# A change to a kernel

A Trainium2 kernel in raw Bass. Each change is traced through the code before it is run; then its result is given, and at the end why.

## The inputs

The reference program's inputs, by name, type and shape:

~~~text
x: float32 [16, 128, 256]
ctx_2048: float32 [16, 128, 256]
mask_BxS2_bk0: bool [16, 128]
L0_attn_W_attn: float32 [256, 768]
L0_attn_b_attn: float32 [768]
L0_attn_W_proj: float32 [256, 256]
L0_attn_b_proj: float32 [256]
L0_ffn_gate_w: float32 [704, 256]
L0_ffn_up_w: float32 [704, 256]
L0_ffn_down_w: float32 [256, 704]
L0_ffn_gate_s: float32 [704]
L0_ffn_up_s: float32 [704]
L0_ffn_down_s: float32 [256]
L1_attn_w_qkv: float32 [768, 256]
L1_attn_b_qkv: float32 [768]
L1_attn_w_out: float32 [256, 256]
L1_attn_b_out: float32 [256]
L1_xattn_norm_w: float32 [256]
L1_xattn_wq: float32 [256, 256]
L1_xattn_wk: float32 [256, 256]
L1_xattn_wv: float32 [256, 256]
L1_xattn_wo: float32 [256, 256]
L1_xattn_wg: float32 [256, 256]
L1_ffn_weight: float32 [256, 256]
L1_ffn_lora_A: float32 [8, 16, 256]
L1_ffn_lora_B: float32 [8, 256, 16]
L1_ffn_router_w: float32 [8, 256]
~~~

## The kernel

This version passes the check below. Parts that the changes do not touch are left out, as marked.

~~~python
import numpy as np
import concourse.bass as bass
from concourse import mybir
from contextlib import ExitStack
f32, bf16, u8, u32 = mybir.dt.float32, mybir.dt.bfloat16, mybir.dt.uint8, mybir.dt.uint32
ACT = mybir.ActivationFunctionType
ALU = mybir.AluOpType
AX = mybir.AxisListType
B, T, D = 16, 128, 256
U = 4
NIT = B // U
KT = D // 128
H0, HX0, H1 = 32, 8, 16
INTER, FT = 704, 6
E, R = 8, 16
MW = D + E * R + E
NEG = -1e30
LN_EPS, RMS_EPS = 1e-5, 1e-6
SLOPE = 2.0 ** (-8.0 / H0)
SCALE0, SCALEX = float(8) ** -0.5, 0.25
HD0, HD1 = 8, 16
K0 = 9 * HD0
K1 = 6 * HD1
STAGES = ["ctxT", "l0_xT", "l0_qk", "l0_r", "l0_c", "l0_ld", "l0_S", "l0_mx", "l0_P", "l0_n", "l0_o", "l0_ln",
# ... lines 25 to 29 left out
def in_order():
    order = []
    for s in STAGES:
        if s in ("m_a", "m_b"):
            continue
        if s == "m_o":
            for u in range(0, U, 2):
                order += [(g, v) for g in ("m_a", "m_b", "m_o") for v in (u, u + 1)]
            continue
        order += [(s, u) for u in range(U)]
    return order
ORDER = in_order()
SLOTS = {"sc": 2, "pr": 2, "o": 2, "p": 3}
TAKES = {
# ... lines 44 to 49 left out
def first_use():
    at, total = {}, {}
    for ring, takes in TAKES.items():
        n = 0
        for stage, u in ORDER:
            at[ring, stage, u] = n
            n += takes.get(stage, 0)
        assert n % SLOTS[ring] == 0
        total[ring] = n
    return at, total
RING_AT, RING_TOTAL = first_use()
X_USE = {"l0": 1, "x0": 2, "f": 3, "l1": 4, "c": 5}
SPLIT_USE = {"l0": 1, "x0": 2, "l1": 3, "c": 4}
MAX_USE = {"l0": 1, "x0": 2, "c": 3}
NORM_USE = {"l0": 1, "x0": 2, "f": 3, "l1": 4, "c_rms": 5, "c": 6, "m": 7}
LOADS_UP_TO = {"l0": 5, "x0": 11, "l1": 17, "c": 23}
VEC_STEPS = 144
def decoder_kernel(nc, t, out):
    ctx = ExitStack()
    with ctx:
        def sb(name, shape, dt=f32):
            return ctx.enter_context(nc.sbuf_tensor(name, shape, dt))
        def sem(name):
            return ctx.enter_context(nc.semaphore(name))
        def per_u(name):
            return [sem(f"{name}{u}") for u in range(U)]
        w_qk0, w_v0, w_p0 = sb("w_qk0", [128, KT, 512]), sb("w_v0", [128, KT, D]), sb("w_p0", [128, KT, D])
        w_gu, w_dn = sb("w_gu", [128, KT, 2 * FT * 128]), sb("w_dn", [128, FT, D])
        w_qk1, w_v1, w_o1 = sb("w_qk1", [128, KT, 512]), sb("w_v1", [128, KT, D]), sb("w_o1", [128, KT, D])
        w_qkc, w_vgc, w_oc = sb("w_qkc", [128, KT, 512]), sb("w_vgc", [128, KT, 512]), sb("w_oc", [128, KT, D])
        w_m, w_b = sb("w_m", [128, KT, MW]), sb("w_b", [128, D])
        b_qk0, b_qk1 = sb("b_qk0", [128, 4]), sb("b_qk1", [128, 4])
        bc_v0, bc_p0, bc_v1, bc_o1 = (sb(n, [128, D]) for n in ("bc_v0", "bc_p0", "bc_v1", "bc_o1"))
        norm_w = sb("norm_w", [128, KT])
        ident, identb = sb("ident", [128, 128]), sb("identb", [128, 128], bf16)
        decay = sb("decay", [128, H1, 128])
        causal_kq, alibi_qk = sb("causal_kq", [128, 128], bf16), sb("alibi_qk", [128, 128], bf16)
        key_bias, iota8 = sb("key_bias", [128, 1]), sb("iota8", [128, E])
        ones8, ones16 = sb("ones8", [128, 4, 32]), sb("ones16", [128, 2, 32])
        ones_row, minus_half = sb("ones_row", [1, 128], bf16), sb("minus_half", [128, 1])
        xc = [sb(f"xc{u}", [128, 2 * D]) for u in range(U)]
        ct = [sb(f"ct{u}", [128, KT, 128]) for u in range(U)]
        xt = [sb(f"xt{u}", [128, KT, 128]) for u in range(U)]
        qf = [sb(f"qf{u}", [128, 512]) for u in range(U)]
        pt = [sb(f"pt{u}", [128, 3, 512], bf16) for u in range(U)]
        sq = [sb(f"sq{u}", [128, 4096], bf16) for u in range(U)]
        sk = [sb(f"sk{u}", [128, 4096], bf16) for u in range(U)]
        v0 = [sb(f"v0{u}", [128, H0, 32]) for u in range(U)]
        vb = [sb(f"vb{u}", [128, H1, 32]) for u in range(U)]
        yb = [sb(f"yb{u}", [128, D]) for u in range(U)]
        nm = [sb(f"nm{u}", [128, H0]) for u in range(U)]
        st = [sb(f"st{u}", [128, 40]) for u in range(U)]
        ix = [sb(f"ix{u}", [128, 8], u32) for u in range(U)]
        mk8 = [sb(f"mk8{u}", [128, 1], u8) for u in range(U)]
        mr8 = [sb(f"mr8{u}", [1, 128], u8) for u in range(U)]
        mk = [sb(f"mk{u}", [128, 1]) for u in range(U)]
        mr = [sb(f"mr{u}", [1, 128], bf16) for u in range(U)]
        pb = sb("pb", [128, SLOTS["p"], 1024])
        sc = ctx.enter_context(nc.psum_tensor("sc", [128, 2, 1024], f32))
        pr = ctx.enter_context(nc.psum_tensor("pr", [128, 2, 512], f32))
        ob = ctx.enter_context(nc.psum_tensor("ob", [128, 2, 512], f32))
        scratch = [nc.dram_tensor(f"scratch{u}", (2 * 3 * 128 * 256,), bf16, kind="Internal").ap() for u in range(U)]
        ring_full = {r: [sem(f"{r}_full{i}") for i in range(n)] for r, n in SLOTS.items()}
        ring_free = {r: [sem(f"{r}_free{i}") for i in range(n)] for r, n in SLOTS.items()}
        w_loaded, scales_loaded, w_scaled = sem("w_loaded"), sem("scales_loaded"), sem("w_scaled")
        pads_zero, ones_set, keys_ones = sem("pads_zero"), sem("ones_set"), sem("keys_ones")
        vec_held, sp_held = sem("vec_held"), sem("sp_held")
        in_loaded, out_stored = per_u("in_loaded"), per_u("out_stored")
        x_ready, xn_ready = per_u("x_ready"), per_u("xn_ready")
        pa_ready, r_ready = per_u("pa_ready"), per_u("r_ready")
        pb_ready, parts_ready = per_u("pb_ready"), per_u("parts_ready")
        parts_stored, stack_loaded = per_u("parts_stored"), per_u("stack_loaded")
        ct_ready = per_u("ct_ready")
        mh_ready, max_loaded = per_u("mh_ready"), per_u("max_loaded")
        var_ready, rstd_ready, xb_ready = per_u("var_ready"), per_u("rstd_ready"), per_u("xb_ready")
        tanh_ready, mask_ready = per_u("tanh_ready"), per_u("mask_ready")
        gap_ready, egap_ready, axw_ready, axt_ready = per_u("gap_ready"), per_u("egap_ready"), per_u("axw_ready"), per_u("axt_ready")
        expert_ready, o_ready, vec_step = per_u("expert_ready"), per_u("o_ready"), sem("vec_step")
        weights = [(w_qk0, "w_qk0"), (w_v0, "w_v0"), (w_p0, "w_p0"), (w_gu, "w_gu"), (w_dn, "w_dn"), (w_qk1, "w_qk1"),
                   (w_v1, "w_v1"), (w_o1, "w_o1"), (w_qkc, "w_qkc"), (w_vgc, "w_vgc"), (w_oc, "w_oc"), (w_m, "w_m")]
        plain = [(w_b, "w_b"), (b_qk0, "b_qk0"), (b_qk1, "b_qk1"), (ident, "ident"), (identb, "identb"), (decay, "decay"),
                 (causal_kq, "causal_kq"), (alibi_qk, "alibi_qk"), (key_bias, "key_bias"), (iota8, "iota8"),
                 (ones8, "ones8"), (ones16, "ones16"), (norm_w, "norm_w")]
        spread = [(bc_v0, "b_v0"), (bc_p0, "b_p0"), (bc_v1, "b_v1"), (bc_o1, "b_o1")]
        N_SCALED = 2 + 4 * KT + FT + 1 + 2 * KT
        N_W = 16 * (len(weights) + len(plain) + len(spread))
        bc_gs, bc_us, bc_ds = pb[:, 0, 0:FT * 128], pb[:, 1, 0:FT * 128], pb[:, 2, 0:D]
        def ffn_space(u):
            return qf[u][:, :], pt[u][:, :, :].rearrange("p a n -> p (a n)").bitcast(f32)[:, 0:D]
        def on_all(name, n):
            return bass.AP(t[name].tensor, 0, [[0, 128], [1, n]])
        def flat(tensor, u_offset, *dims):
            return bass.AP(tensor, u_offset, [list(d) for d in dims])
        def pads(tensor, blocks, per, width):
            return bass.AP(tensor, 0, [[blocks * per * 32, 128], [per * 32, blocks], [32 + width, per], [1, width]])
        def at_slot(ring, stage, u, k=0):
            n = RING_AT[ring, stage, u] + k
            return n % SLOTS[ring], n // SLOTS[ring]
        def wait_full(eng, it, ring, stage, u, k=0):
            slot, before = at_slot(ring, stage, u, k)
            eng.wait_ge(ring_full[ring][slot], it * (RING_TOTAL[ring] // SLOTS[ring]) + (before + 1))
            return slot
        def wait_free(eng, it, ring, stage, u, k=0):
            slot, before = at_slot(ring, stage, u, k)
            eng.wait_ge(ring_free[ring][slot], it * (RING_TOTAL[ring] // SLOTS[ring]) + (before + 1))
            return slot
        def wait_attended(eng, it, stage, u):
            p, before = at_slot("p", stage, u, TAKES["p"][stage] - 1)
            eng.wait_ge(ring_free["p"][p], it * (RING_TOTAL["p"] // SLOTS["p"]) + (before + 2))
            return at_slot("o", stage, u)[0]
        def wait_use(eng, it, semaphore, use, per_iteration, step=1):
            eng.wait_ge(semaphore, it * (per_iteration * step) + use * step)
        block = ctx.enter_context(nc.Block())
        @block.sync
        def _(sp):
            sp.dma_start(bc_gs[:, 0:INTER], on_all("gate_s", INTER)).then_inc(scales_loaded, 16)
            sp.dma_start(bc_us[:, 0:INTER], on_all("up_s", INTER)).then_inc(scales_loaded, 16)
            sp.dma_start(bc_ds, on_all("down_s", D)).then_inc(scales_loaded, 16)
            for dst, name in weights:
                sp.dma_start(dst[:, :, :], t[name].rearrange("(k p) n -> p k n", p=128)).then_inc(w_loaded, 16)
            for dst, name in plain:
                dims = "p a b -> p (a b)"
                d = dst[:, :, :].rearrange(dims) if len(dst.shape) == 3 else dst[:, :]
                s = t[name].rearrange(dims) if len(dst.shape) == 3 else t[name]
                sp.dma_start(d, s).then_inc(w_loaded, 16)
            for dst, name in spread:
                sp.dma_start(dst[:, :], on_all(name, D)).then_inc(w_loaded, 16)
            def store_parts(it, u, layer, hd):
                wait_use(sp, it, parts_ready[u], SPLIT_USE[layer], 4)
                row = 128 // hd * 256
                for c in range(3):
                    for side in range(2):
                        dst = flat(scratch[u].tensor, (3 * side + c) * hd * row, (256, 128 // hd), (row, hd), (1, 256))
                        sp.dma_start(dst, pt[u][:, c, 256 * side:256 * side + 256]).then_inc(parts_stored[u], 16)
            def load_stacks(it, u, layer):
                wait_use(sp, it, parts_stored[u], SPLIT_USE[layer], 4, 96)
                dram = scratch[u].tensor
                if layer == "l0":
                    row, keys = 4096, 3 * 8 * 4096
                    for c in range(3):
                        sp.dma_start(sq[u][24 * c:24 * c + 24, :], flat(dram, c * 8 * row, (0, 3), (row, 8), (1, row)))\
                          .then_inc(stack_loaded[u], 16)
                    sp.dma_start(sk[u][0:72, :], flat(dram, keys, (0, 3), (row, 24), (1, row))).then_inc(stack_loaded[u], 16)
                    sp.dma_start(sk[u][72:74, :], t["ones2"]).then_inc(stack_loaded[u], 16)
                    return
                row, part, keys = 2048, 16 * 2048, 3 * 16 * 2048
                for first, n, c in ((0, 3, 0), (48, 2, 1), (80, 1, 2)):
                    sp.dma_start(sq[u][first:first + 16 * n, 0:2048], flat(dram, c * part, (0, n), (row, 16), (1, row)))\
                      .then_inc(stack_loaded[u], 16)
                    sp.dma_start(sk[u][first:first + 16 * n, 0:2048], flat(dram, keys, (row, 16 * n), (1, row)))\
                      .then_inc(stack_loaded[u], 16)
            def load_max(it, u, layer, rows, first):
                slot, before = at_slot("pr", f"{layer}_mx", u)
                sp.wait_ge(ring_free["pr"][slot], it * (RING_TOTAL["pr"] // 2) + (before + 2))
                for j in range(2):
                    sp.dma_start(sq[u][first + j:first + j + 1, 0:rows * 128], pt[u][0:rows, j, 0:128])\
                      .then_inc(max_loaded[u], 16)
            with sp.Fori(0, NIT) as it:
                for u in range(U):
                    b = it * U + u
                    sp.dma_start(xc[u][:, 0:D], t["x"][b]).then_inc(in_loaded[u], 16)
                    sp.dma_start(xc[u][:, D:2 * D], t["ctx"][b]).then_inc(in_loaded[u], 16)
                    sp.dma_start(mk8[u][:, :], t["mask_col"][b]).then_inc(in_loaded[u], 16)
                    sp.dma_start(mr8[u][:, :], t["mask_row"][b]).then_inc(in_loaded[u], 16)
                for stage, u in ORDER:
                    if stage == "l0_c":
                        store_parts(it, u, "l0", HD0)
                    elif stage in ("x0_c", "l1_c", "c_c"):
                        store_parts(it, u, stage[:-2], HD1)
                    elif stage in ("l0_ld", "x0_ld", "l1_ld", "c_ld"):
                        load_stacks(it, u, stage[:-3])
                    elif stage == "l0_mx":
                        load_max(it, u, "l0", H0, K0)
                    elif stage in ("x0_mx", "c_mx"):
                        load_max(it, u, stage[:-3], 16, K1)
                    elif stage == "m_ln":
                        wait_use(sp, it, o_ready[u], 1, 1)
                        sp.dma_start(out[it * U + u], qf[u][:, 0:D]).then_inc(out_stored[u], 16)
                for u in range(U):
                    wait_use(sp, it, out_stored[u], 1, 1, 16)
                    sp.sem_inc(sp_held, 1)
        @block.gpsimd
        def _(pool):
            for u in range(U):
                nc.gpsimd.memset(v0[u][:, :, :], 0.0).then_inc(pads_zero, 1)
                nc.gpsimd.memset(vb[u][:, :, :], 0.0).then_inc(pads_zero, 1)
            nc.gpsimd.memset(ones_row[:, :], 1.0).then_inc(ones_set, 1)
            nc.gpsimd.memset(minus_half[:, :], -0.5).then_inc(ones_set, 1)
            pool.wait_ge(w_loaded, N_W)
            pool.wait_ge(ones_set, 2)
            def rstd(it, u, layer):
                wait_use(pool, it, var_ready[u], NORM_USE[layer], 7)
                nc.gpsimd.tensor_tensor(st[u][:, 11:12], st[u][:, 10:11], minus_half[:, :], ALU.pow).then_inc(rstd_ready[u], 1)
            with pool.Fori(0, NIT) as it:
                for stage, u in ORDER:
                    if stage == "l0_xT":
                        wait_use(pool, it, in_loaded[u], 4, 4, 16)
                        nc.gpsimd.tensor_tensor(yb[u][:, :], xc[u][:, 0:D], bc_p0[:, :], ALU.add).then_inc(xb_ready[u], 1)
                    elif stage == "l1_xT":
                        wait_use(pool, it, x_ready[u], X_USE["f"], 5)
                        nc.gpsimd.tensor_tensor(yb[u][:, :], xc[u][:, 0:D], bc_o1[:, :], ALU.add).then_inc(xb_ready[u], 1)
                    elif stage in ("l0_o", "f_o", "l1_o", "c_o", "m_o"):
                        rstd(it, u, stage[:-2])
                    elif stage == "x0_n":
                        rstd(it, u, "x0")
# ... lines 255 to 257 left out
        def _(act):
            act.wait_ge(w_loaded, N_W)
            act.wait_ge(pads_zero, 2 * U)
            def transposed(it, u, stage, dst, ready):
                slot = wait_full(act, it, "pr", stage, u)
                src = pr[:, slot, 0:D].rearrange("p (k n) -> p k n", k=KT)
                nc.scalar.activation(dst[:, :, :], src, ACT.Copy).then_inc(ready, 1)
                return slot
            def second_part(it, u, layer):
                wait_use(act, it, r_ready[u], SPLIT_USE[layer], 4)
                nc.scalar.activation(pt[u][:, 1, :], qf[u][:, :], ACT.Copy).then_inc(pb_ready[u], 1)
            def max_high(it, u, layer, rows):
                slot = wait_full(act, it, "pr", f"{layer}_mx", u)
                nc.scalar.activation(pt[u][0:rows, 0, 0:128], pr[0:rows, slot, 0:128], ACT.Copy).then_inc(mh_ready[u], 1)
            def exps(it, u, layer, chunks, scale, bias):
                for c in range(chunks):
                    s = wait_full(act, it, "sc", f"{layer}_P", u, c)
                    p = wait_free(act, it, "p", f"{layer}_P", u, c)
                    nc.scalar.activation(pb[:, p, :], sc[:, s, :], ACT.Exp, bias=bias, scale=scale)\
                      .then_inc(ring_full["p"][p], 1)
            with act.Fori(0, NIT) as it:
                for stage, u in ORDER:
# ... lines 280 to 283 left out
                    elif stage in ("l0_xT", "f_xT", "l1_xT", "c_xT", "m_xT"):
                        slot = wait_full(act, it, "pr", stage, u)
                        src = pr[:, slot, 0:D].rearrange("p (k n) -> p k n", k=KT)
                        nc.scalar.activation(xt[u][:, :, :], src, ACT.Copy).then_inc(ring_free["pr"][slot], 1)
                    elif stage in ("l0_qk", "l1_qk"):
# ... lines 289 to 300 left out
                        nc.scalar.activation(yb[u][:, :], pr[:, slot, D:2 * D], ACT.Tanh, scale=0.5).then_inc(ring_free["pr"][slot], 1)
                    elif stage in ("l0_r", "x0_r", "l1_r", "c_r"):
                        second_part(it, u, stage[:-2])
                    elif stage == "l0_mx":
                        max_high(it, u, "l0", H0)
                    elif stage in ("x0_mx", "c_mx"):
                        max_high(it, u, stage[:-3], 16)
                    elif stage == "l0_P":
                        exps(it, u, "l0", 4, SCALE0, key_bias[:, 0:1])
                    elif stage == "x0_P":
                        exps(it, u, "x0", 4, SCALEX, 0.0)
                    elif stage == "c_P":
                        wait_use(act, it, mask_ready[u], 1, 1)
                        exps(it, u, "c", 2, SCALEX, mk[u][:, 0:1])
                    elif stage == "f_gu":
                        for c in range(2):
                            n = 512 if c == 0 else 256
                            s = wait_full(act, it, "sc", stage, u, c)
                            nc.scalar.activation(ffn_space(u)[c], sc[:, s, 0:n], ACT.Tanh, scale=0.5).then_inc(tanh_ready[u], 1)
                    elif stage == "l1_n":
                        slot = wait_attended(act, it, "l1_P", u)
                        src = ob[:, slot, 0:D].rearrange("p (k n) -> p k n", k=KT)
                        nc.scalar.activation(xt[u][:, :, :], src, ACT.Copy).then_inc(ring_free["o"][slot], 1)
                    elif stage == "m_a":
                        wait_use(act, it, gap_ready[u], 1, 1)
                        nc.scalar.activation(st[u][:, 20:21], st[u][:, 19:20], ACT.Exp).then_inc(egap_ready[u], 1)
                    elif stage == "m_b":
                        slot = wait_full(act, it, "pr", stage, u)
                        nc.scalar.activation(yb[u][:, 128:256], pr[:, slot, 0:128], ACT.Copy).then_inc(ring_free["pr"][slot], 1)
        @block.vector
        def _(dve):
            for r, n in SLOTS.items():
                for i in range(n):
                    dve.sem_inc(ring_free[r][i], 1)
            for u in range(U):
                nc.vector.memset(sk[u][96:98, :], 1.0).then_inc(keys_ones, 1)
            dve.wait_ge(w_loaded, N_W)
            dve.wait_ge(scales_loaded, 48)
            nc.vector.memset(pb[:, 0, INTER:FT * 128], 0.0).then_inc(w_scaled, 1)
            nc.vector.memset(pb[:, 1, INTER:FT * 128], 0.0).then_inc(w_scaled, 1)
            dve.wait_ge(w_scaled, 2)
            for k in range(KT):
                for first, tiles, scales, tile in ((0, 4, bc_gs, 0), (512, 4, bc_us, 0), (1024, 2, bc_gs, 4), (1280, 2, bc_us, 4)):
                    cols = w_gu[:, k, first:first + 128 * tiles]
                    nc.vector.tensor_tensor(cols, cols, scales[:, 128 * tile:128 * (tile + tiles)], ALU.mult).then_inc(w_scaled, 1)
            for j in range(FT):
                nc.vector.scalar_tensor_tensor(w_dn[:, j, :], w_dn[:, j, :], 0.5, bc_ds, ALU.mult, ALU.mult).then_inc(w_scaled, 1)
            nc.vector.tensor_scalar(w_oc[:, :, :], w_oc[:, :, :], 0.5, None, ALU.mult).then_inc(w_scaled, 1)
            for k in range(KT):
                for cols in (w_qkc[:, k, 0:D], w_vgc[:, k, D:2 * D]):
                    nc.vector.tensor_scalar(cols, cols, norm_w[:, k:k + 1], None, ALU.mult).then_inc(w_scaled, 1)
            dve.wait_ge(w_scaled, N_SCALED)
            dve.wait_ge(pads_zero, 2 * U)
            with dve.Fori(0, NIT) as it:
                steps = [0]
                def link(ins):
                    ins.then_inc(vec_step, 1)
                    steps[0] += 1
                    dve.wait_ge(vec_step, it * VEC_STEPS + steps[0])
                def link_alone(ins):
                    link(ins)
                    dve.sem_inc(vec_held, 1)
                def residual(it, u, layer, use):
                    wait_use(dve, it, pa_ready[u], use, 4)
                    nc.vector.tensor_tensor(qf[u][:, :], qf[u][:, :], pt[u][:, 0, :], ALU.subtract).then_inc(r_ready[u], 1)
                def third_part(it, u, layer):
                    wait_use(dve, it, pb_ready[u], SPLIT_USE[layer], 4)
                    nc.vector.tensor_tensor(pt[u][:, 2, :], qf[u][:, :], pt[u][:, 1, :], ALU.subtract).then_inc(parts_ready[u], 1)
                def statistics(u, src, eps):
                    link_alone(nc.vector.bn_stats(st[u][:, 0:6], src))
                    link(nc.vector.bn_aggr(st[u][:, 8:10], st[u][:, 0:6]))
                    nc.vector.tensor_scalar(st[u][:, 10:11], st[u][:, 9:10], eps, None, ALU.add).then_inc(var_ready[u], 1)
                def layer_norm(it, u, layer, dst, ready):
                    wait_use(dve, it, rstd_ready[u], NORM_USE[layer], 7)
                    nc.vector.tensor_scalar(dst, yb[u][:, :], st[u][:, 8:9], st[u][:, 11:12], ALU.subtract, ALU.mult)\
                      .then_inc(ready, 1)
                def maxima(it, u, layer, chunks):
                    for c in range(chunks):
                        s = wait_full(dve, it, "sc", f"{layer}_S", u, c)
                        if layer == "l0":
                            half, i0 = c // 2, 2 * (c % 2)
                            dst = nm[u][:, :].rearrange("p (t g i) -> p t i g", t=2, g=4)[:, half, i0:i0 + 2, :]
                            src = sc[:, s, :].rearrange("p (i g n) -> p i g n", i=2, g=4)
                        elif layer == "x0":
                            dst = nm[u][:, 4 * c:4 * c + 4]
                            src = sc[:, s, :].rearrange("p (a n) -> p a n", a=4)
                        else:
                            dst = nm[u][:, 8 * c:8 * c + 8]
                            src = sc[:, s, :].rearrange("p (a n) -> p a n", a=8)
                        ins = nc.vector.tensor_reduce(dst, src, AX.X, ALU.max, negate=True)
                        ins.then_inc(ring_free["sc"][s], 1)
                def max_low(it, u, layer, rows):
                    slot, _ = at_slot("pr", f"{layer}_mx", u)
                    wait_use(dve, it, mh_ready[u], MAX_USE[layer], 3)
                    nc.vector.tensor_tensor(pt[u][0:rows, 1, 0:128], pr[0:rows, slot, 0:128], pt[u][0:rows, 0, 0:128], ALU.subtract)\
                      .then_inc(ring_free["pr"][slot], 1)
                def add_residual(it, u, stage, x):
                    slot = wait_full(dve, it, "pr", stage, u)
                    ins = nc.vector.tensor_tensor(yb[u][:, :], pr[:, slot, 0:D], x, ALU.add)
                    ins.then_inc(ring_free["pr"][slot], 1)
                    slot, before = at_slot("pr", stage, u)
                    dve.wait_ge(ring_free["pr"][slot], it * (RING_TOTAL["pr"] // 2) + (before + 2))
                for stage, u in ORDER:
                    x = xc[u][:, 0:D]
                    if stage == "ctxT":
                        wait_use(dve, it, in_loaded[u], 4, 4, 16)
                        nc.vector.tensor_scalar(mr[u][:, :], mr8[u][:, :], -1.0, -NEG, ALU.add, ALU.mult).then_inc(mask_ready[u], 1)
                        nc.vector.tensor_scalar(mk[u][:, :], mk8[u][:, :], -1.0, -NEG, ALU.add, ALU.mult).then_inc(mask_ready[u], 1)
                    elif stage in ("l0_qk", "l1_qk"):
                        layer = stage[:-3]
                        b_qk, bc_v = (b_qk0, bc_v0) if layer == "l0" else (b_qk1, bc_v1)
                        slot = wait_full(dve, it, "pr", stage, u, 0)
                        src = pr[:, slot, :].rearrange("p (a n) -> p a n", a=4)
# ... lines 414 to 493 left out
                    elif stage == "l1_P":
                        for c in range(2):
                            s = wait_full(dve, it, "sc", stage, u, c)
                            p = wait_free(dve, it, "p", stage, u, c)
                            nc.vector.tensor_tensor(pb[:, p, :], sc[:, s, :], decay[:, 8 * c:8 * c + 8, :].rearrange("p h n -> p (h n)"), ALU.mult)\
                              .then_inc(ring_full["p"][p], 1)
                    elif stage == "m_a":
# ... lines 501 to 507 left out
                    elif stage == "m_b":
# ... lines 509 to 512 left out
                        link(nc.vector.tensor_tensor(st[u][:, 23:24], st[u][:, 22:23], st[u][:, 20:21], ALU.mult))
                        link(nc.vector.tensor_scalar(st[u][:, 0:8], iota8[:, :], st[u][:, 32:33], st[u][:, 22:23], ALU.is_equal, ALU.mult))
                        link(nc.vector.tensor_scalar(st[u][:, 24:32], iota8[:, :], st[u][:, 33:34], st[u][:, 23:24], ALU.is_equal, ALU.mult))
                        link(nc.vector.tensor_tensor(st[u][:, 0:8], st[u][:, 0:8], st[u][:, 24:32], ALU.add))
                        nc.vector.tensor_tensor(yb[u][:, 0:128].rearrange("p (e r) -> p e r", e=E),
# ... lines 518 to 529 left out
        def _(pe):
            pe.wait_ge(w_loaded, N_W)
            pe.wait_ge(w_scaled, N_SCALED)
            pe.wait_ge(ones_set, 2)
            pe.wait_ge(keys_ones, U)
            def transpose2(it, u, stage, src):
                slot = wait_free(pe, it, "pr", stage, u)
                for k in range(KT):
                    ins = nc.tensor.transpose(pr[:, slot, 128 * k:128 * k + 128], src[:, 128 * k:128 * k + 128], ident[:, :])
                ins.then_inc(ring_full["pr"][slot], 1)
            def project(it, u, stage, k, work):
                slot = wait_free(pe, it, "pr", stage, u, k)
                for cols, left, right, tiles in work:
                    for i in range(tiles):
                        ins = nc.tensor.matmul(pr[:, slot, cols], left(i), right(i), start=(i == 0), stop=(i == tiles - 1))
                ins.then_inc(ring_full["pr"][slot], 1)
            def qk_work(u, w):
                return [(slice(128 * a, 128 * a + 128), lambda i, a=a: w[:, i, 128 * a:128 * a + 128], lambda i: xt[u][:, i, :], KT)
                        for a in range(4)]
            def out_work(u, w, src, tiles=KT):
                return [(slice(0, D), lambda i: src[:, i, :], lambda i: w[:, i, :], tiles)]
            def head0(n):
                half, i, g = n // 16, n // 4 % 4, n % 4
                return (4 * half + g) * 4 + i
            def head1(n):
                half, i, g = n // 8, n // 4 % 2, n % 4
                return (4 * half + g) * 2 + i
            def scores0(it, u, stage, c, k, left, right, mask):
                s = wait_free(pe, it, "sc", stage, u, c)
                for j in range(2):
                    nc.tensor.matmul(sc[:, s, 512 * j:512 * j + 512], identb[:, :], mask[:, :].unsqueeze(1).broadcast_to([128, 4, 128]),
                                     start=True, stop=False, skip_group_check=True)
                for n in range(8):
                    h = head0(8 * c + n)
                    cols = slice(128 * h, 128 * h + 128)
                    ins = nc.tensor.matmul(sc[:, s, 128 * n:128 * n + 128], left[0:k, cols], right[0:k, cols],
                                           start=False, stop=(n % 4 == 3), skip_group_check=True)
                ins.then_inc(ring_full["sc"][s], 1)
            def scores_x(it, u, stage, c, k, left, right):
                s = wait_free(pe, it, "sc", stage, u, c)
                for n in range(2):
                    h = 2 * c + n if stage == "x0_S" else headx(2 * c + n)
                    for half in range(2):
                        a = 256 * h + 128 * half
                        ins = nc.tensor.matmul(sc[:, s, 512 * n + 256 * half:512 * n + 256 * half + 256], left[0:k, a:a + 128],
                                               right[0:k, 256 * h:256 * h + 256], start=True, stop=True)
                ins.then_inc(ring_full["sc"][s], 1)
            def headx(n):
                return 2 * (n % 4) + n // 4
            def scores1(it, u, stage, c, k, left, right, row=None):
                s = wait_free(pe, it, "sc", stage, u, c)
                if row is not None:
                    for j in range(2):
                        nc.tensor.matmul(sc[:, s, 512 * j:512 * j + 512], ones_row[:, :], row[:, :].unsqueeze(1).broadcast_to([1, 4, 128]),
                                         start=True, stop=False, skip_group_check=True)
                for n in range(8):
                    h = 8 * c + n if row is not None else head1(8 * c + n)
                    cols = slice(128 * h, 128 * h + 128)
                    ins = nc.tensor.matmul(sc[:, s, 128 * n:128 * n + 128], left[0:k, cols], right[0:k, cols],
                                           start=(row is None), stop=True, skip_group_check=True)
                ins.then_inc(ring_full["sc"][s], 1)
            def values(it, u, stage, c, chunks, todo):
# ... lines 592 to 594 left out
                for kind in range(2):
                    for g, src, cols, first, v, ones in todo:
                        w = v if kind == 0 else ones
                        if w is None:
                            continue
                        dst = cols if kind == 0 else slice(cols.start + D, cols.stop + D)
                        ins = nc.tensor.matmul(ob[32 * g:32 * g + 32, slot, dst], w, pb[:, p, src],
                                               start=(first and kind == 0), stop=True, skip_group_check=True)
                ins.then_inc(ring_free["p"][p], 1)
# ... lines 604 to 624 left out
            def attend(it, u, layer, chunks, scores):
                stage = f"{layer}_P"
                slot, before = at_slot("pr", "ctxT", u) if layer == "x0" else at_slot("pr", f"{layer}_qk", u, 1)
                pe.wait_ge(ring_free["pr"][slot], it * (RING_TOTAL["pr"] // 2) + (before + 2))
                for c in range(chunks + 1):
                    if c < chunks:
                        scores(c)
                    if c == 1:
                        wait_free(pe, it, "o", stage, u)
                    if c >= 1:
                        values(it, u, stage, c - 1, chunks, values_of(u, layer, c - 1))
            def xt_in(it, u, stage):
                slot, before = at_slot("pr", stage.split("_")[0] + "_xT", u)
                pe.wait_ge(ring_free["pr"][slot], it * (RING_TOTAL["pr"] // 2) + (before + 2))
            def stack_in(it, u, layer):
                pe.wait_ge(stack_loaded[u], it * (16 * 23) + 16 * LOADS_UP_TO[layer])
            with pe.Fori(0, NIT) as it:
                for stage, u in ORDER:
# ... lines 643 to 660 left out
                    elif stage == "c_qk":
                        xt_in(it, u, stage)
                        wait_use(pe, it, ct_ready[u], 1, 1)
                        q_and_k = qk_work(u, w_qkc)
                        q_and_k = q_and_k[:2] + [(cols, left, lambda i: ct[u][:, i, :], KT) for cols, left, _, _ in q_and_k[2:]]
                        project(it, u, stage, 0, q_and_k)
                        project(it, u, stage, 1, [(slice(0, D), lambda i: ct[u][:, i, :], lambda i: w_vgc[:, i, 0:D], KT),
                                                  (slice(D, 2 * D), lambda i: xt[u][:, i, :], lambda i: w_vgc[:, i, D:2 * D], KT)])
                    elif stage == "l0_S":
                        stack_in(it, u, "l0")
                        for c in range(4):
                            scores0(it, u, stage, c, K0, sq[u], sk[u], alibi_qk)
                    elif stage == "x0_S":
                        stack_in(it, u, "x0")
                        for c in range(4):
                            scores_x(it, u, stage, c, K1, sq[u], sk[u])
                    elif stage == "c_S":
                        stack_in(it, u, "c")
                        wait_use(pe, it, mask_ready[u], 1, 1, 2)
                        for c in range(2):
                            scores1(it, u, stage, c, K1, sq[u], sk[u], mr[u])
                    elif stage in ("l0_mx", "x0_mx", "c_mx"):
                        layer, rows = stage[:-3], H0 if stage == "l0_mx" else 16
# ... lines 684 to 687 left out
                        slot = wait_free(pe, it, "pr", stage, u)
                        nc.tensor.transpose(pr[0:rows, slot, 0:128], nm[u][:, 0:rows], ident[:, :]).then_inc(ring_full["pr"][slot], 1)
                    elif stage == "l0_P":
                        wait_use(pe, it, max_loaded[u], 1, 3, 32)
                        attend(it, u, "l0", 4, lambda c: scores0(it, u, stage, c, K0 + 2, sk[u], sq[u], causal_kq))
                    elif stage == "x0_P":
                        wait_use(pe, it, max_loaded[u], 2, 3, 32)
                        attend(it, u, "x0", 4, lambda c: scores_x(it, u, stage, c, K1 + 2, sk[u], sq[u]))
                    elif stage == "l1_P":
                        stack_in(it, u, "l1")
                        attend(it, u, "l1", 2, lambda c: scores1(it, u, stage, c, K1, sk[u], sq[u]))
                    elif stage == "c_P":
                        wait_use(pe, it, max_loaded[u], 3, 3, 32)
                        attend(it, u, "c", 2, lambda c: scores1(it, u, stage, c, K1 + 2, sk[u], sq[u]))
                    elif stage in ("l0_o", "l1_o", "c_o"):
                        layer = stage[:-2]
                        slot, before = at_slot("o", f"{layer}_P", u)
                        pe.wait_ge(ring_free["o"][slot], it * (RING_TOTAL["o"] // 2) + (before + 2))
                        project(it, u, stage, 0, out_work(u, {"l0": w_p0, "l1": w_o1, "c": w_oc}[layer], xt[u]))
                    elif stage == "f_gu":
                        xt_in(it, u, stage)
                        for c in range(2):
                            s = wait_free(pe, it, "sc", stage, u, c)
                            first, tiles = (0, 8) if c == 0 else (1024, 4)
                            for a in range(tiles):
                                for i in range(KT):
                                    ins = nc.tensor.matmul(sc[:, s, 128 * a:128 * a + 128], w_gu[:, i, first + 128 * a:first + 128 * a + 128],
                                                           xt[u][:, i, :], start=(i == 0), stop=(i == KT - 1))
                            ins.then_inc(ring_full["sc"][s], 1)
                    elif stage == "f_o":
                        for c in range(2):
                            s, before = at_slot("sc", "f_gu", u, c)
                            pe.wait_ge(ring_free["sc"][s], it * (RING_TOTAL["sc"] // 2) + (before + 2))
                        ht = sq[u][:, :].bitcast(f32)
                        slot = wait_free(pe, it, "pr", stage, u)
                        for j in range(FT):
                            ins = nc.tensor.matmul(pr[:, slot, 0:D], ht[:, 128 * j:128 * j + 128], w_dn[:, j, :], start=(j == 0), stop=(j == FT - 1))
                        ins.then_inc(ring_full["pr"][slot], 1)
                    elif stage == "m_a":
                        xt_in(it, u, stage)
                        s = wait_free(pe, it, "sc", stage, u)
                        for i in range(KT):
                            ins = nc.tensor.matmul(sc[:, s, 0:MW], xt[u][:, i, :], w_m[:, i, :], start=(i == 0), stop=(i == KT - 1), skip_group_check=True)
                        ins.then_inc(ring_full["sc"][s], 1)
                    elif stage == "m_b":
                        wait_use(pe, it, axw_ready[u], 1, 1)
                        slot = wait_free(pe, it, "pr", stage, u)
                        nc.tensor.transpose(pr[:, slot, 0:128], yb[u][:, 0:128], ident[:, :]).then_inc(ring_full["pr"][slot], 1)
                    elif stage == "m_o":
                        slot, before = at_slot("pr", "m_b", u)
                        pe.wait_ge(ring_free["pr"][slot], it * (RING_TOTAL["pr"] // 2) + (before + 2))
                        s, _ = at_slot("sc", "m_a", u)
                        nc.tensor.matmul(sc[:, s, 0:D], yb[u][:, 128:256], w_b[:, :], start=False, stop=True, skip_group_check=True)\
                          .then_inc(expert_ready[u], 1)
def layouts(a):
    import ml_dtypes
    bf = ml_dtypes.bfloat16
    def heads(hd):
        p = np.arange(128)
        return np.concatenate([(2 * (p // hd) + tile) * hd + p % hd for tile in range(2)])
    def tiled(v):
        return np.ascontiguousarray(v.reshape(-1, 128).T)
    p0, p1 = heads(HD0), heads(HD1)
    q0, k0 = p0, D + p0
    q1, k1 = p1, D + p1
    wa, ba = a["L0_attn_W_attn"], a["L0_attn_b_attn"]
    w1, b1 = a["L1_attn_w_qkv"].T, a["L1_attn_b_qkv"]
    wide = np.zeros((D, FT * 128 - INTER), np.float32)
    g, up = np.concatenate([a["L0_ffn_gate_w"].T, wide], 1), np.concatenate([a["L0_ffn_up_w"].T, wide], 1)
    down = np.concatenate([a["L0_ffn_down_w"].T, np.zeros((FT * 128 - INTER, D), np.float32)], 0)
    mask = a["mask_BxS2_bk0"]
    start = 2.0 ** (-2.0 ** (-(np.log2(H1) - 3)))
    slopes = np.array([start ** (i + 1) for i in range(H1)], np.float32)
    lam = np.exp(-slopes).astype(np.float32)
    i = np.arange(128)
    diff = (i[None, :] - i[:, None]).astype(np.float32)
    n = np.arange(H1)
    order = (4 * (n // 8) + n % 4) * 2 + n // 4 % 2
    decay = np.where(diff[:, None, :] >= 0, lam[order][None, :, None] ** np.maximum(diff, 0)[:, None, :], 0).astype(np.float32)
    causal = np.where(diff >= 0, 0.0, NEG)
    alibi = np.where(diff.T <= 0, NEG, 0.0)
    alibi = np.where(i[None, :] <= i[:, None], i[None, :] * (SLOPE / SCALE0), NEG)
    ones8, ones16 = np.zeros((128, 4, 32), np.float32), np.zeros((128, 2, 32), np.float32)
    for j in range(4):
        ones8[:, j, 8 * j:8 * j + 8] = 1
    for j in range(2):
        ones16[:, j, 16 * j:16 * j + 16] = 1
    return {
        "x": a["x"], "ctx": a["ctx_2048"], "mask_col": mask.reshape(B, 128, 1), "mask_row": mask.reshape(B, 1, 128),
        "w_qk0": wa[:, np.concatenate([q0, k0])], "w_v0": wa[:, 2 * D:], "w_p0": a["L0_attn_W_proj"],
        "b_qk0": tiled(ba[np.concatenate([q0, k0])]), "b_v0": ba[2 * D:], "b_p0": a["L0_attn_b_proj"],
        "w_gu": np.concatenate([g[:, :512], up[:, :512], g[:, 512:], up[:, 512:]], 1), "w_dn": down,
        "gate_s": a["L0_ffn_gate_s"], "up_s": a["L0_ffn_up_s"], "down_s": a["L0_ffn_down_s"],
        "w_qk1": w1[:, np.concatenate([q1, k1])], "w_v1": w1[:, 2 * D:], "w_o1": a["L1_attn_w_out"].T,
        "b_qk1": tiled(b1[np.concatenate([q1, k1])]), "b_v1": b1[2 * D:], "b_o1": a["L1_attn_b_out"],
        "norm_w": tiled(a["L1_xattn_norm_w"]),
        "w_qkc": np.concatenate([a["L1_xattn_wq"].T[:, p1], a["L1_xattn_wk"].T[:, p1]], 1),
        "w_vgc": np.concatenate([a["L1_xattn_wv"].T, a["L1_xattn_wg"].T], 1), "w_oc": a["L1_xattn_wo"].T,
        "w_m": np.concatenate([a["L1_ffn_weight"].T, a["L1_ffn_lora_A"].reshape(E * R, D).T, a["L1_ffn_router_w"].T], 1),
        "w_b": a["L1_ffn_lora_B"].transpose(0, 2, 1).reshape(E * R, D),
        "ident": np.eye(128, dtype=np.float32), "identb": np.eye(128).astype(bf), "decay": decay,
        "causal_kq": causal.astype(bf), "alibi_qk": alibi.astype(bf), "key_bias": (i * SLOPE).astype(np.float32).reshape(128, 1),
        "iota8": np.tile(np.arange(E, dtype=np.float32), (128, 1)), "ones8": ones8, "ones16": ones16,
        "ones2": np.ones((2, 4096), bf),
    }
def kernel(**inputs):
    import concourse.bacc as bacc
    from concourse.bass_utils import run_bass_kernel_spmd
    nc = bacc.Bacc("TRN2", target_bir_lowering=False, num_devices=1)
    arrays, t = {}, {}
    for name, a in layouts({k: np.asarray(v) for k, v in inputs.items()}).items():
        a = np.ascontiguousarray(a)
        arrays[f"in_{name}"] = a
        t[name] = nc.dram_tensor(f"in_{name}", a.shape, mybir.dt.from_np(a.dtype), kind="ExternalInput").ap()
    out = nc.dram_tensor("out", (B, T, D), f32, kind="ExternalOutput").ap()
    decoder_kernel(nc, t, out)
    r = run_bass_kernel_spmd(nc, [arrays], core_ids=[0])
    return r.results[0]["out"]
~~~

## The check

Each version is built for the chip and then run in the instruction-level simulator with its race detector on. The run must end, and the outputs must be finite and agree with the reference within bounds. A version can fail by a data race, a semaphore race, a deadlock, NaN or inf, wrong values, a read of memory that it has not written, or a refusal by the build. The simulator fills memory that was never written with NaN and refuses most reads of bytes that still belong to an earlier tile. The race detector takes semaphore waits and drains, with what follows from them, as order. Queue order serves between TensorE's matmuls and transposes, except in the row-tile case below; on another engine it does not order a compute instruction's write after an earlier compute instruction's read, whatever the distance. It also counts as data races, when nothing orders them, two engines on one PSUM bank and 32-partition quadrant, reads included; two matmuls from different row tiles of one tiling mode into one bank and quadrant; and two Pool instructions in which different Q7 cores both read or both write the same 16 partitions, the cores being counted from each operand's start partition. A wait on an engine's compute instruction covers its earlier compute instructions. Most reads of SBUF or PSUM bytes last written under another tensor's name are refused, padding included.

## Change 1, to the kernel above

~~~diff
--- before.py
+++ after.py
@@ -125,13 +125,14 @@
         tanh_ready, mask_ready = per_u("tanh_ready"), per_u("mask_ready")
         gap_ready, egap_ready, axw_ready, axt_ready = per_u("gap_ready"), per_u("egap_ready"), per_u("axw_ready"), per_u("axt_ready")
         expert_ready, o_ready, vec_step = per_u("expert_ready"), per_u("o_ready"), sem("vec_step")
+        wide_masks = [pb[:, 2, 128 * i:128 * i + 128] for i in range(2)]
         weights = [(w_qk0, "w_qk0"), (w_v0, "w_v0"), (w_p0, "w_p0"), (w_gu, "w_gu"), (w_dn, "w_dn"), (w_qk1, "w_qk1"),
                    (w_v1, "w_v1"), (w_o1, "w_o1"), (w_qkc, "w_qkc"), (w_vgc, "w_vgc"), (w_oc, "w_oc"), (w_m, "w_m")]
-        plain = [(w_b, "w_b"), (b_qk0, "b_qk0"), (b_qk1, "b_qk1"), (ident, "ident"), (identb, "identb"), (decay, "decay"),
-                 (causal_kq, "causal_kq"), (alibi_qk, "alibi_qk"), (key_bias, "key_bias"), (iota8, "iota8"),
+        plain = [(w_b, "w_b"), (b_qk0, "b_qk0"), (b_qk1, "b_qk1"), (ident, "ident"), (decay, "decay"), (wide_masks[0], "causal_kq"),
+                 (wide_masks[1], "alibi_qk"), (key_bias, "key_bias"), (iota8, "iota8"),
                  (ones8, "ones8"), (ones16, "ones16"), (norm_w, "norm_w")]
         spread = [(bc_v0, "b_v0"), (bc_p0, "b_p0"), (bc_v1, "b_v1"), (bc_o1, "b_o1")]
-        N_SCALED = 2 + 4 * KT + FT + 1 + 2 * KT
+        N_SCALED = 2 + 4 * KT + FT + 3 + 1 + 2 * KT
         N_W = 16 * (len(weights) + len(plain) + len(spread))
         bc_gs, bc_us, bc_ds = pb[:, 0, 0:FT * 128], pb[:, 1, 0:FT * 128], pb[:, 2, 0:D]
         def ffn_space(u):
@@ -190,7 +191,7 @@
                         sp.dma_start(sq[u][24 * c:24 * c + 24, :], flat(dram, c * 8 * row, (0, 3), (row, 8), (1, row)))\
                           .then_inc(stack_loaded[u], 16)
                     sp.dma_start(sk[u][0:72, :], flat(dram, keys, (0, 3), (row, 24), (1, row))).then_inc(stack_loaded[u], 16)
-                    sp.dma_start(sk[u][72:74, :], t["ones2"]).then_inc(stack_loaded[u], 16)
+                    sp.dma_start(sk[u][72:74, :], sk[u][96:98, :]).then_inc(stack_loaded[u], 16)
                     return
                 row, part, keys = 2048, 16 * 2048, 3 * 16 * 2048
                 for first, n, c in ((0, 3, 0), (48, 2, 1), (80, 1, 2)):
@@ -204,6 +205,7 @@
                 for j in range(2):
                     sp.dma_start(sq[u][first + j:first + j + 1, 0:rows * 128], pt[u][0:rows, j, 0:128])\
                       .then_inc(max_loaded[u], 16)
+            sp.wait_ge(keys_ones, U)
             with sp.Fori(0, NIT) as it:
                 for u in range(U):
                     b = it * U + u
@@ -345,6 +347,8 @@
                     nc.vector.tensor_tensor(cols, cols, scales[:, 128 * tile:128 * (tile + tiles)], ALU.mult).then_inc(w_scaled, 1)
             for j in range(FT):
                 nc.vector.scalar_tensor_tensor(w_dn[:, j, :], w_dn[:, j, :], 0.5, bc_ds, ALU.mult, ALU.mult).then_inc(w_scaled, 1)
+            for narrow, wide in ((causal_kq, wide_masks[0]), (alibi_qk, wide_masks[1]), (identb, ident)):
+                nc.vector.tensor_copy(narrow[:, :], wide[:, :]).then_inc(w_scaled, 1)
             nc.vector.tensor_scalar(w_oc[:, :, :], w_oc[:, :, :], 0.5, None, ALU.mult).then_inc(w_scaled, 1)
             for k in range(KT):
                 for cols in (w_qkc[:, k, 0:D], w_vgc[:, k, D:2 * D]):
@@ -740,8 +744,6 @@
                         nc.tensor.matmul(sc[:, s, 0:D], yb[u][:, 128:256], w_b[:, :], start=False, stop=True, skip_group_check=True)\
                           .then_inc(expert_ready[u], 1)
 def layouts(a):
-    import ml_dtypes
-    bf = ml_dtypes.bfloat16
     def heads(hd):
         p = np.arange(128)
         return np.concatenate([(2 * (p // hd) + tile) * hd + p % hd for tile in range(2)])
@@ -765,7 +767,6 @@
     order = (4 * (n // 8) + n % 4) * 2 + n // 4 % 2
     decay = np.where(diff[:, None, :] >= 0, lam[order][None, :, None] ** np.maximum(diff, 0)[:, None, :], 0).astype(np.float32)
     causal = np.where(diff >= 0, 0.0, NEG)
-    alibi = np.where(diff.T <= 0, NEG, 0.0)
     alibi = np.where(i[None, :] <= i[:, None], i[None, :] * (SLOPE / SCALE0), NEG)
     ones8, ones16 = np.zeros((128, 4, 32), np.float32), np.zeros((128, 2, 32), np.float32)
     for j in range(4):
@@ -785,10 +786,9 @@
         "w_vgc": np.concatenate([a["L1_xattn_wv"].T, a["L1_xattn_wg"].T], 1), "w_oc": a["L1_xattn_wo"].T,
         "w_m": np.concatenate([a["L1_ffn_weight"].T, a["L1_ffn_lora_A"].reshape(E * R, D).T, a["L1_ffn_router_w"].T], 1),
         "w_b": a["L1_ffn_lora_B"].transpose(0, 2, 1).reshape(E * R, D),
-        "ident": np.eye(128, dtype=np.float32), "identb": np.eye(128).astype(bf), "decay": decay,
-        "causal_kq": causal.astype(bf), "alibi_qk": alibi.astype(bf), "key_bias": (i * SLOPE).astype(np.float32).reshape(128, 1),
+        "ident": np.eye(128, dtype=np.float32), "decay": decay,
+        "causal_kq": causal.astype(np.float32), "alibi_qk": alibi.astype(np.float32), "key_bias": (i * SLOPE).astype(np.float32).reshape(128, 1),
         "iota8": np.tile(np.arange(E, dtype=np.float32), (128, 1)), "ones8": ones8, "ones16": ones16,
-        "ones2": np.ones((2, 4096), bf),
     }
 def kernel(**inputs):
     import concourse.bacc as bacc
~~~

### Trace

1. The hunks, in order.
 - `wide_masks`: two new f32 views, `pb[:, 2, 0:128]` and `pb[:, 2, 128:256]`.
 - `plain`: `identb`, `causal_kq` and `alibi_qk` lose their loads; the two views take "causal_kq" and "alibi_qk". `N_SCALED` gains 3.
 - `load_stacks`, l0: `sk[u][72:74, :]` is now filled from `sk[u][96:98, :]`.
 - SP: `sp.wait_ge(keys_ones, U)` before its loop.
 - Vector prologue: three `tensor_copy` into `causal_kq`, `alibi_qk`, `identb`, each incrementing `w_scaled`.
 - `layouts`: `bf`, `identb`, `ones2` and a dead `alibi` line go; the masks become float32.

2. Counts. `plain` falls from 13 entries to 12: w_b, b_qk0, b_qk1, ident, decay, two masks, key_bias, iota8, ones8, ones16, norm_w. `N_W = 16 * (12 + 12 + 4)` = 448, and the three load loops issue 12 + 12 + 4 = 28 DMAs of 16, also 448. For `w_scaled`: 2 memsets, 4 * 2 = 8 on `w_gu`, 6 on `w_dn`, 3 copies, 1 on `w_oc`, 2 * 2 = 4 norm scalings, total 24. `N_SCALED = 2 + 8 + 6 + 3 + 1 + 4` = 24. Both counts agree.

3. `load_stacks` for l0. Who writes `sk[u][96:98, :]`? `nc.vector.memset(sk[u][96:98, :], 1.0).then_inc(keys_ones, 1)`, four times for U = 4, at the head of the Vector program. SP waits for 4 before its loop, so the writes precede the new reads, and the bytes carry the name `sk`. Are rows 96 and 97 written later? The hd-16 loads cover `first` 0 with 48 rows, 48 with 32, 80 with 16, ending at row 95. The l0 load ends at row 71, then 72:74. So those rows stay at one. Shapes are [2, 4096] bf16 on both sides, and source and destination rows do not meet. The increment is still 16, so l0 still makes five loads, as `LOADS_UP_TO["l0"]` = 5 asks.

4. Does the new SP wait create a cycle? The memsets come before `dve.wait_ge(w_loaded, N_W)` and after only `sem_inc` instructions; they need nothing from SP. SP has issued every prologue load by then. The wait is always met.

5. The three copies. `tensor_copy` from f32 SBUF to bf16 SBUF on the Vector engine, [128, 128] on both sides; VectorE converts in its datapath and no PSUM is involved. `ident` is still loaded under `w_loaded`, for which Vector waits 448. The readers of the narrow tensors visible here are on TensorE, which waits `w_scaled` for `N_SCALED`, so the copies precede them. `causal` holds -1e30, representable in bf16's exponent range. These points hold.

6. Where do the wide masks lie? The line left unchanged reads `bc_gs, bc_us, bc_ds = pb[:, 0, 0:FT * 128], pb[:, 1, 0:FT * 128], pb[:, 2, 0:D]`. With D = 256, `bc_ds` is slot 2, columns 0 to 255. `wide_masks[0]` is slot 2, columns 0 to 127; `wide_masks[1]` is slot 2, columns 128 to 255. Question: do the views share bytes with the down scales? Yes: in each partition the two masks cover exactly the 1024 bytes of `bc_ds`.

7. Who writes those bytes, and when? SP issues `sp.dma_start(bc_ds, on_all("down_s", D)).then_inc(scales_loaded, 16)` third, and later, in the `plain` loop, the two mask loads with `w_loaded`. Could a wait separate them? Between them come the 12 weight loads and the first entries of `plain`, all `dma_start`; SP holds no `wait_ge` before the added one on `keys_ones`, which stands after all prologue loads. Vector's `dve.wait_ge(scales_loaded, 48)` does not hold SP back. The Trainium skill's page "DMA: Bandwidth & Descriptors" states that two DMAs through one engine are not ordered and that a later one may finish its write before an earlier one; only the completion semaphore orders them. So the `down_s` write and the mask writes to slot 2 are unordered: a write-write race on SBUF, on every run.

8. Does Vector's later waiting help? It waits for `w_loaded` 448 and `scales_loaded` 48, so reads are ordered after all the writes. The final bytes are one or the other set, however, while both are needed: `scalar_tensor_tensor(w_dn[:, j, :], w_dn[:, j, :], 0.5, bc_ds, ...)` needs `down_s`, and the copies need the masks. Should the masks land last, `w_dn` is multiplied by 0, -1e30 and alibi values and the feed-forward result is ruined. Should the scales land last, the masks are ruined. Values would be wrong either way, but only downstream of the race.

9. Remaining places: the first attention use of slot 2. `wait_free` for ring "p" can pass early, since Vector increments `ring_free` at its start. `exps` also waits `ring_full["sc"]`, which TensorE raises only after `N_SCALED`, hence after the `w_dn` scaling and the copies. This reuse is ordered. The removed `ones2` tensor has no reader left in the printed lines, and `bf` was used only in lines that changed. `values` and `values_of` are partly left out; nothing above rests on them.

10. Weighing. The counts, the ones copy and the conversions hold. The overlap of `wide_masks` with `bc_ds` gives two sets of SP loads into the same bytes with no wait between them, met in the prologue with the race detector on. Wrong values would also follow, but only after the loads have raced. The forecast is failure by a data race on `pb[:, 2, 0:256]`.

Verdict before the run: it fails with a data race (chance of passing: 2 in 100).

### Result

The version failed with a data race.

~~~text
RaceCondition: Single-core race (core 0)
WRITE(pb) without proper synchronization with prior op WRITE(pb) that updates scales_loaded to 48, but this WRITE only waited on scales_loaded >= 0. Both are SDMA packets (numbered per (queue, engine) ring, over the whole run, in the order their producers registered them): prior is packets on HWDGE queue of SP (qSPDynamicHW) engines 0,1,2,3,4,5,6,7,8,9,10,11,12,13,14,15 (#2 on engine 0); current is packets on HWDGE queue of SP (qSPDynamicHW) engines 0,1,2,3,4,5,6,7,8,9,10,11,12,13,14,15 (#20 on engine 0): same ring (engine 0), but no packet from #2 up to (not including) #20 carries DMB or WB,  [cut]
Prior Instruction I-54 :  SP DMACopy out=[dt.float32@pb_set+2048:[[3072, 128], [1, 256]]] in=[dt.float32@in_down_s_set:[[0, 128], [1, 256]]] queue=qSPDynamicHW mode=Copy oob_is_err=True cce_op=AluOpType.bypass single_packet=False ant_dge_precooked=True  update:S[scales_loaded]+=16
Current Instruction I-72 :  SP DMACopy out=[dt.float32@pb_set+2048:[[3072, 128], [1, 128]]] in=[dt.float32@in_causal_kq_set:[[128, 128], [1, 128]]] queue=qSPDynamicHW mode=Copy oob_is_err=True cce_op=AluOpType.bypass single_packet=False ant_dge_precooked=True  update:S[w_loaded]+=16
~~~

## Trying a fix

Steps 6 and 7 found it. Prior I-54, #2, is the `down_s` load into `pb_set+2048`, 256 columns; current I-72, #20, is the `causal_kq` load of 128 columns at that offset. The printed message is cut after "DMB or WB,". The repair can give `wide_masks` bytes of their own.

~~~diff
--- before.py
+++ after.py
@@ -126,5 +126,5 @@
         gap_ready, egap_ready, axw_ready, axt_ready = per_u("gap_ready"), per_u("egap_ready"), per_u("axw_ready"), per_u("axt_ready")
         expert_ready, o_ready, vec_step = per_u("expert_ready"), per_u("o_ready"), sem("vec_step")
-        wide_masks = [pb[:, 2, 128 * i:128 * i + 128] for i in range(2)]
+        wide_masks = [pb[:, 2, D + 128 * i:D + 128 * i + 128] for i in range(2)]
         weights = [(w_qk0, "w_qk0"), (w_v0, "w_v0"), (w_p0, "w_p0"), (w_gu, "w_gu"), (w_dn, "w_dn"), (w_qk1, "w_qk1"),
                    (w_v1, "w_v1"), (w_o1, "w_o1"), (w_qkc, "w_qkc"), (w_vgc, "w_vgc"), (w_oc, "w_oc"), (w_m, "w_m")]
~~~

The masks now fill slot 2, columns 256 to 511, inside 1024 and clear of `bc_ds` and of both gate and up scales. Counts stay 448 and 24. Reuse of slot 2 still follows the copies through `w_scaled`, `ring_full["sc"]` and TensorE's wait. What remains is the ones copy from rows 96 and 97, which the race could have hidden, and any left-out line that writes those rows or reads the narrow masks early. Both look unlikely. Chance of passing: 91 in 100.

The patched version passed the check.

The patched version passed, so the run confirms that masks on columns 256 to 511 of slot 2 no longer meet `bc_ds`, and the ones copy and later reuse of the slot showed no second fault; it was not run on a chip. The patch cures the fault by giving separate bytes. It adds no wait and gives up no part of the change. The forecast marks its remarks on left-out lines as a risk.

## Why change 1 failed

The deciding rule is in the message and on the Trainium skill's page "DMA: Bandwidth & Descriptors": one queue does not order two DMAs' writes; a wait on the first one's full semaphore count does. Before the change each mask was loaded into a tensor of its own, so no load shared bytes with `bc_ds`. A chip would be harmed: where a later write lands, down scales or mask values are lost, and both are needed (not run).

The trace in hindsight. The forecast before the run was right. Step 6 decided it by laying the views over `bc_ds`, and step 7 found no wait between the loads; both hold and rest on printed lines alone. The counts of 448 and 24 agree on a recount. Step 8 is false where it says that the final bytes are one or the other set: each load is spread over 16 engines and nothing orders them across engines, so the two sets can also end up mixed. Its conclusion stands, since values are wrong in every such case. They are a second consequence of the same overlap: a wait between the loads alone would order the writes and still lose the down scales, while separate columns keep both. The patched version's pass settles, for the simulator and for these hunks together, the ones copy from `sk[u][96:98, :]`, the added `keys_ones` wait, the three copies and the later reuse of slot 2. By reading alone, steps 3 and 9 also assume that the left-out lines write neither rows 96 and 97 of `sk` nor slot 2 too early.

To carry over. When a load is redirected into a staging region of an existing buffer, lay its columns against every other view of that buffer still needed then, and find the semaphore wait, not queue order, between any two DMAs that write the same bytes. Where both contents are needed at once, separate bytes are the cure.
